# Positions of the late per-chunk work inside the last attention iteration

A Trainium2 kernel in raw Bass, reviewed for correctness before it was run.

## The reference

~~~python
import numpy as np
import jax
import jax.numpy as jnp
def _softmax(x, axis=-1):
    return jax.nn.softmax(x, axis=axis)
def _gelu(x):
    return jax.nn.gelu(x, approximate=True)
def _silu(x):
    return jax.nn.silu(x)
def _sigmoid(x):
    return jax.nn.sigmoid(x)
def _layernorm(x, axis=-1, eps=1e-05):
    m = jnp.mean(x, axis=axis, keepdims=True)
    v = jnp.var(x, axis=axis, keepdims=True)
    return (x - m) / jnp.sqrt(v + eps)
def _scatter_add(tgt, idx, src, axis=0):
    return tgt.at[idx].add(src)
def _segment_sum(src, seg, n):
    return jax.ops.segment_sum(src, seg, n)
kernel_name = 'mk_adaln_d1_jaxref_r8_694864'
def setup_inputs(seed: int=0):
    np.random.seed(seed)
    _w = jnp.asarray
    def _L0_attn_setup():
        import jax, jax.numpy as jnp
        import numpy as np
        HIDDEN = 256
        NUM_HEADS = 16
        HEAD_DIM = HIDDEN // NUM_HEADS
        key = jax.random.key(seed)
        ks = jax.random.split(key, 5)
        B, S, H = (2, 256, HIDDEN)
        qkv_bound = float(np.sqrt(6.0 / (H + 3 * H)))
        out_bound = float(np.sqrt(6.0 / (H + H)))
        return {'x': jax.random.normal(ks[0], (B, S, H), dtype=jnp.float32), 'W_qkv': jax.random.uniform(ks[1], (3 * H, H), minval=-qkv_bound, maxval=qkv_bound, dtype=jnp.float32), 'b_qkv': jnp.zeros((3 * H,), dtype=jnp.float32), 'W_out': jax.random.uniform(ks[2], (H, H), minval=-out_bound, maxval=out_bound, dtype=jnp.float32), 'b_out': jnp.zeros((H,), dtype=jnp.float32)}
    _L0_attn_in = _L0_attn_setup()
    def _L0_ffn_setup():
        import jax, jax.numpy as jnp
        import numpy as np
        H = 256
        I = 176
        E = 16
        G = 4
        TOPK_GROUP = 2
        K = 4
        SI = 2 * I
        SCALE = 1.0
        NORM = True
        B, S = (4, 64)
        def _swiglu(h):
            g, u = jnp.split(h, 2, axis=-1)
            return jax.nn.silu(g) * u
        def _combine_weights(xt, gate_w):
            T = xt.shape[0]
            scores = jax.nn.softmax(xt @ gate_w.T, axis=-1)
            group_scores = scores.reshape(T, G, E // G).max(axis=-1)
            _, gidx = jax.lax.top_k(group_scores, TOPK_GROUP)
            gmask = jnp.zeros((T, G), bool).at[jnp.arange(T)[:, None], gidx].set(True)
            emask = jnp.repeat(gmask, E // G, axis=1)
            masked = jnp.where(emask, scores, 0.0)
            w, eidx = jax.lax.top_k(masked, K)
            if NORM:
                w = w / (w.sum(-1, keepdims=True) + 1e-20)
            w = w * SCALE
            return jnp.zeros((T, E), xt.dtype).at[jnp.arange(T)[:, None], eidx].add(w)
        key = jax.random.key(seed)
        ks = jax.random.split(key, 6)
        sc = lambda fan_in: 1.0 / np.sqrt(fan_in)
        return {'x': jax.random.normal(ks[0], (B, S, H), jnp.float32), 'gate_w': jax.random.normal(ks[1], (E, H), jnp.float32) * sc(H), 'expert_up_w': jax.random.normal(ks[2], (E, 2 * I, H), jnp.float32) * sc(H), 'expert_down_w': jax.random.normal(ks[3], (E, H, I), jnp.float32) * sc(I), 'shared_up_w': jax.random.normal(ks[4], (2 * SI, H), jnp.float32) * sc(H), 'shared_down_w': jax.random.normal(ks[5], (H, SI), jnp.float32) * sc(SI)}
    _L0_ffn_in = _L0_ffn_setup()
    _L0_c = _w((lambda *s: np.random.randn(*s).astype(np.float32) * 0.05)(2, 256))
    _L0_wmod = _w((lambda *s: np.random.randn(*s).astype(np.float32) * 0.05)(256, 6 * 256) * 256 ** (-0.5))
    _d = {'L0_attn_x': _L0_attn_in['x'], 'L0_attn_W_qkv': _L0_attn_in['W_qkv'], 'L0_attn_b_qkv': _L0_attn_in['b_qkv'], 'L0_attn_W_out': _L0_attn_in['W_out'], 'L0_attn_b_out': _L0_attn_in['b_out'], 'L0_ffn_gate_w': _L0_ffn_in['gate_w'], 'L0_ffn_expert_up_w': _L0_ffn_in['expert_up_w'], 'L0_ffn_expert_down_w': _L0_ffn_in['expert_down_w'], 'L0_ffn_shared_up_w': _L0_ffn_in['shared_up_w'], 'L0_ffn_shared_down_w': _L0_ffn_in['shared_down_w'], 'L0_c': _L0_c, 'L0_wmod': _L0_wmod}
    _x0 = _d['L0_attn_x']
    _d['L0_attn_x'] = jax.random.normal(jax.random.fold_in(jax.random.key(seed), 1), (2, 1024, 256), dtype=_x0.dtype)
    del _x0
    return _d
def reference(L0_attn_x, L0_attn_W_qkv, L0_attn_b_qkv, L0_attn_W_out, L0_attn_b_out, L0_ffn_gate_w, L0_ffn_expert_up_w, L0_ffn_expert_down_w, L0_ffn_shared_up_w, L0_ffn_shared_down_w, L0_c, L0_wmod):
    def _L0_attn_ref(x, W_qkv, b_qkv, W_out, b_out):
        import jax, jax.numpy as jnp
        import numpy as np
        HIDDEN = 256
        NUM_HEADS = 16
        HEAD_DIM = HIDDEN // NUM_HEADS
        B, S, H = x.shape
        qkv = x @ W_qkv.T + b_qkv
        q, k, v = jnp.split(qkv, 3, axis=-1)
        def to_heads(t):
            return t.reshape(B, S, NUM_HEADS, HEAD_DIM).transpose(0, 2, 1, 3)
        q, k, v = (to_heads(q), to_heads(k), to_heads(v))
        scale = HEAD_DIM ** (-0.5)
        scores = jnp.einsum('bnqd,bnkd->bnqk', q, k) * scale
        causal = jnp.triu(jnp.ones((S, S), dtype=bool), k=1)
        scores = jnp.where(causal, -jnp.inf, scores)
        attn = jax.nn.softmax(scores, axis=-1)
        out = jnp.einsum('bnqk,bnkd->bnqd', attn, v)
        out = out.transpose(0, 2, 1, 3).reshape(B, S, H)
        return out @ W_out.T + b_out
    def _L0_ffn_ref(x, gate_w, expert_up_w, expert_down_w, shared_up_w, shared_down_w):
        import jax, jax.numpy as jnp
        import numpy as np
        H = 256
        I = 176
        E = 16
        G = 4
        TOPK_GROUP = 2
        K = 4
        SI = 2 * I
        SCALE = 1.0
        NORM = True
        B, S = (4, 64)
        def _swiglu(h):
            g, u = jnp.split(h, 2, axis=-1)
            return jax.nn.silu(g) * u
        def _combine_weights(xt, gate_w):
            T = xt.shape[0]
            scores = jax.nn.softmax(xt @ gate_w.T, axis=-1)
            group_scores = scores.reshape(T, G, E // G).max(axis=-1)
            _, gidx = jax.lax.top_k(group_scores, TOPK_GROUP)
            gmask = jnp.zeros((T, G), bool).at[jnp.arange(T)[:, None], gidx].set(True)
            emask = jnp.repeat(gmask, E // G, axis=1)
            masked = jnp.where(emask, scores, 0.0)
            w, eidx = jax.lax.top_k(masked, K)
            if NORM:
                w = w / (w.sum(-1, keepdims=True) + 1e-20)
            w = w * SCALE
            return jnp.zeros((T, E), xt.dtype).at[jnp.arange(T)[:, None], eidx].add(w)
        Bq, Sq, _ = x.shape
        xt = x.reshape(-1, H)
        cw = _combine_weights(xt, gate_w)
        out = jnp.zeros_like(xt)
        for e in range(E):
            a = _swiglu(xt @ expert_up_w[e].T)
            out = out + cw[:, e:e + 1] * (a @ expert_down_w[e].T)
        out = out + _swiglu(xt @ shared_up_w.T) @ shared_down_w.T
        return out.reshape(Bq, Sq, H)
    x = L0_attn_x
    mod = (_silu(L0_c) @ L0_wmod).reshape(L0_c.shape[0], 6, 1, -1)
    sa, ca, ga, sb, cb, gb = (mod[:, 0], mod[:, 1], mod[:, 2], mod[:, 3], mod[:, 4], mod[:, 5])
    ga = (2 * (ga >= 0) - 1) * jnp.maximum(jnp.abs(ga), 0.25)
    gb = (2 * (gb >= 0) - 1) * jnp.maximum(jnp.abs(gb), 0.25)
    h = _layernorm(x, axis=-1) * (1 + ca) + sa
    x = x + ga * _L0_attn_ref(h, L0_attn_W_qkv, L0_attn_b_qkv, L0_attn_W_out, L0_attn_b_out)
    h = _layernorm(x, axis=-1) * (1 + cb) + sb
    x = x + gb * _L0_ffn_ref(h, L0_ffn_gate_w, L0_ffn_expert_up_w, L0_ffn_expert_down_w, L0_ffn_shared_up_w, L0_ffn_shared_down_w)
    return x
_drawn_inputs = setup_inputs
def setup_inputs(seed=0):
    import zlib
    import numpy as np
    out = dict(_drawn_inputs(seed))
    spreads = {'L0_attn_b_qkv': (0.0, 0.309), 'L0_attn_b_out': (0.0, 0.303)}
    factors = {'L0_attn_W_qkv': 2.676}
    for name, (base, spread) in spreads.items():
        noise = np.random.default_rng([zlib.crc32(name.encode()), seed]).standard_normal(out[name].shape)
        drawn = base * np.exp(spread * noise) if base else spread * noise
        out[name] = jnp.asarray(drawn.astype(out[name].dtype))
    for name, factor in factors.items():
        out[name] = (out[name] * factor).astype(out[name].dtype)
    return out
~~~

## The kernel before

This version passed the check below.

Parts that the change does not touch are left out, as marked.

~~~python
from contextlib import ExitStack
import concourse.bass as bass
from concourse import mybir
F32 = mybir.dt.float32
BF16 = mybir.dt.bfloat16
ALU = mybir.AluOpType
ACT = mybir.ActivationFunctionType
AX = mybir.AxisListType
P = 128
B, S, H = 2, 1024, 256
NH, HD = 16, 16
T = B * S
KH = H // P
NT = T // P
CH = 512
NC = T // CH
TPC = CH // P
HG = 4
NG = NH // HG
NIT = B * NG
KT = S // P
EPS = 1e-5
SCALE = float(HD) ** -0.5
NEG = -1.0e30
F32R = mybir.dt.float32r
NE, EI = 16, 176
NGR, TOPG, TOPK = 4, 2, 4
EPG = NE // NGR
SI = 2 * EI
NSH = -(-SI // P)
NRT = NE * EI // P
NFT = NSH + NRT
WF = 2 * KH * P + H
CWRING = 2
CW_LAG = 4
WRING = 5
AHEAD = 2
assert NFT % WRING == 0 and NRT % CWRING == 0
CW_RUNS = [[(e, max(0, e * EI - i * P), min(P, (e + 1) * EI - i * P))
            for e in range(i * P // EI, ((i + 1) * P - 1) // EI + 1)] for i in range(NRT)]
def cw_count(i):
    return 16 * sum(len(CW_RUNS[k]) for k in range(i % CWRING, i + 1, CWRING))
ROUTE_STEPS = 24
SLOTS = 3
LAST_SLOT = (NIT - 1) % SLOTS
SLOT_ORDER = [i for i in range(SLOTS) if i != LAST_SLOT] + [LAST_SLOT]
EARLY_BYTES = 4 * (4 * KH * CH + 2 * CH + 2 * KH * 2 * H + 2 * KH * H + KH * 6 * H + 4 + H)
LATE_BYTES = 4 * (2 * KH * CH + TPC * H + B * KH * H + KH * NE + NE * NE + NGR * NGR
                  + TPC * (6 + 8 * NE + 3 * NGR + 2 * NGR * NGR + 2 * NE * NE)
                  + (CWRING + 1) * CH)
Q_PARTS = (0, 1, 2, 0, 1, 0)
K_PARTS = (0, 0, 0, 1, 1, 2)
NPR = len(Q_PARTS) * HD
NAUG = NPR + 3
STAGE_DMAS = S // CH + 1
PART_RUNS = (((0, 3, 0), (3, 2, 0), (5, 1, 0)), ((0, 3, 0), (3, 2, 1), (5, 1, 2)))
assert all(Q_PARTS[f + i] == p + i for f, n, p in PART_RUNS[0] for i in range(n))
assert all(K_PARTS[f + i] == p for f, n, p in PART_RUNS[1] for i in range(n))
ROWS = [(i, True, 0, (i + 1) * P) for i in range(TPC)]
for _i in range(TPC, KT):
    ROWS += [(_i, False, 0, CH), (_i, True, CH, (_i + 1) * P - CH)]
STEPS = [(qc, kt) for qc in range(S // CH) for kt in range(TPC * (qc + 1))]
NS = len(STEPS)
UNITS = len(ROWS) * HG
HEADS = NS * HG
EXP = 2
RING = 3
assert UNITS % RING == 0 and HEADS % RING == 0
assert len(ROWS) == NS
def on_diagonal(s):
    qc, kt = STEPS[s]
    return kt >= TPC * qc
EXTRA = 120
PRODUCTS_AFTER = HG - 1
def masked_before(s):
    return sum(HG // 2 for t in range(s) if on_diagonal(t))
NMASK = masked_before(NS)
def interleave():
    unit_cost = [w + 200 for _, _, _, w in ROWS for _ in range(HG)]
    head_cost = [CH - max(0, kt - TPC * qc) * P + EXTRA for qc, kt in STEPS for _ in range(HG)]
    order, u, units, heads = [], 0, 0, 0
    for p in range(HEADS):
        s = p // HG
        order.append(("scores", p))
        heads += head_cost[p]
        while u < UNITS and units * sum(head_cost) < heads * sum(unit_cost):
            order.append(("unit", u))
            units += unit_cost[u]
            u += 1
            if u == HG * TPC:
                order.append(("parts", 0))
        if p % HG == PRODUCTS_AFTER:
            order.append(("products", s - 1))
            if s == 1:
                order.append(("max", 1))
            if s == 3:
                order.append(("out", 1))
            if s == 6:
                order.append(("max", 0))
            if s == 8:
                order.append(("out", 0))
    assert u == UNITS and order.index(("parts", 0)) < order.index(("max", 0))
    return order
ORDER = interleave()
BACK = (7, 4)
LATE_TURN, LATE_ROOT, LATE_TURN2 = (0, 7), 3, 5
M_ORDER = (0, 2, 1, 3)
QK_RING = 3
PER = 3
OVER = PER * (4 * KH + 4)
LN2_STEPS = 2 * TPC + 2
STATS_AT, AGGR_AT, ROOT_AT, NORM_AT = 1, 2, 3, 4
TURN2_AT = (6, 8)
LOGITS_AT = 10
SOFTMAX_AT, EXP_AT, ROUTE_AT = 11, 12, 13
TURNW_AT = NFT - 1
PROJECT = {}
for _c, _f in ((2, 12), (3, 18)):
    PROJECT.update({_f: [("turn", _c, 0)], _f + 1: [("turn", _c, 1)], _f + 2: [("project", _c, 0)],
                    _f + 4: [("project", _c, 1)]})
def LATE_BANK(c, i):
    return i if c < S // CH else 7
def program(nc, x, wqk, bqk, wv, bv, wout, bout, cT, wmod, wgate, wffn, qkd, cwd, out):
    with ExitStack() as ctx:
        scope = [ctx]
        def sb(name, shape, dt):
            return scope[-1].enter_context(nc.sbuf_tensor(name, shape, dt))
        def sem(name):
            return ctx.enter_context(nc.semaphore(name))
        X = sb("X", [P, NT, H], F32)
        Wo = sb("Wo", [P, KH, H], F32)
        Bo = sb("Bo", [P, H], F32)
        cS = sb("cS", [P, KH, B], F32)
        cE = sb("cE", [P, 3, KH, B], F32)
        modT = sb("modT", [P, 10, B], F32)
        gbS, gbN, gbA = (sb(n, [P, KH, B], F32) for n in ("gbS", "gbN", "gbA"))
        gate = sb("gate", [P, B, H], F32)
        gbias = sb("gbias", [P, B, H], F32)
        ident = sb("ident", [P, P], F32)
        identb = sb("identb", [P, P], BF16)
        mask = sb("mask", [P, P], BF16)
        stats = sb("stats", [P, NT, 6], F32)
        mv = sb("mv", [P, NT, 2], F32)
        vare, rvar, rstd = (sb(n, [P, NT], F32) for n in ("vare", "rvar", "rstd"))
        stats2 = sb("stats2", [P, TPC, 6], F32)
        mv2 = sb("mv2", [P, TPC, 2], F32)
        vare2, rvar2, rstd2 = (sb(n, [P, TPC], F32) for n in ("vare2", "rvar2", "rstd2"))
        modC = sb("modC", [P, 6, NC], F32)
        AP = sb("AP", [P, 2, 3, 4, CH], BF16)
        PT = [AP[:, i] for i in range(2)]
        A = AP[:, :, :, :, :].rearrange("p i a m c -> p (i a m c)").bitcast(F32)[:, 0:NIT * CH].rearrange(
            "p (q t n d) -> p q t n d", n=NIT, q=S // CH, t=TPC)
        OT = [sb(f"OT{i}", [P, CH], F32) for i in range(2)]
        mxA = sb("mxA", [P, KT, HG], F32)
        mxB = sb("mxB", [P, TPC, HG], F32)
        mr = sb("mr", [P, HG, TPC], F32)
        MP = sb("MP", [P, 3, HG, TPC], BF16)
        MT = [sb(f"MT{i}", [3 * HG * TPC, P], BF16) for i in range(2)]
        R = sb("R", [P, TPC, HG], F32)
        tick = sb("tick", [P, NMASK], F32)
        early = ctx.enter_context(ExitStack())
        scope.append(early)
        hh = [sb(f"hh{i}", [P, KH, CH], F32R) for i in range(2)]
        hl = [sb(f"hl{i}", [P, KH, CH], F32R) for i in range(2)]
        Rq = [sb(f"Rq{i}", [P, CH], F32) for i in range(2)]
        Wqkh, Wqkl = (sb(n, [P, KH, 2 * H], F32R) for n in ("Wqkh", "Wqkl"))
        Wvh, Wvl = (sb(n, [P, KH, H], F32R) for n in ("Wvh", "Wvl"))
        Wm = sb("Wm", [P, KH, 6 * H], F32)
        Bqk = sb("Bqk", [P, 4], F32)
        Bv = sb("Bv", [P, H], F32)
        scope.pop().close()
        AT = sb("AT", [P, KH, CH], F32)
        xm = sb("xm", [P, TPC, H], F32)
        hv = sb("hv", [P, KH, CH], F32)
        Wog = sb("Wog", [P, B, KH, H], F32)
        Wg = sb("Wg", [P, KH, NE], F32)
        lower = sb("lower", [P, NE, NE], F32)
        lowg = sb("lowg", [P, NGR, NGR], F32)
        cwT = sb("cwT", [NE, CH], F32)
        cwb = [sb(f"cwb{i}", [P, CH], F32) for i in range(CWRING)]
        rt = {name: sb("rt_" + name, [P, TPC] + shape, F32) for name, shape in (
            ("max", []), ("sum", []), ("rec", []), ("logit", [NE]), ("exp", [NE]), ("score", [NE]), ("group", [NGR]),
            ("ggt", [NGR, NGR]), ("geq", [NGR, NGR]), ("grank", [NGR]),
            ("gsel", [NGR]), ("kept", [NE]), ("masked", [NE]), ("gt", [NE, NE]), ("eq", [NE, NE]),
            ("rank", [NE]), ("w", [NE]), ("wsum", []), ("weps", []), ("wrec", []), ("cw", [NE]))}
        pad = EARLY_BYTES - LATE_BYTES
        if pad > 0:
            sb("room", [P, pad // 4], F32)
        scope.append(ctx.enter_context(ExitStack()))
        Vall = sb("Vall", [P, NIT, KT, HG, 32], F32)
        Qs, Ks, Vst = {}, {}, {}
        for i in SLOT_ORDER:
            Qs[i] = sb(f"Qs{i}", [P, S // CH, HG, CH], BF16)
            Ks[i] = sb(f"Ks{i}", [P, HG, S], BF16)
            Vst[i] = sb(f"Vst{i}", [P, KT, HG * 32], F32)
        Pr = [sb(f"Pr{i}", [P, 2, CH], F32) for i in range(4)]
        raw = Qs[2][:, :, :, :].rearrange("p a j c -> p (a j c)").bitcast(F32)
        Wqk = raw[:, 0:KH * 2 * H].rearrange("p (k n) -> p k n", k=KH)
        Wv = raw[:, KH * 2 * H:KH * 3 * H].rearrange("p (k n) -> p k n", k=KH)
        cB = raw[:, KH * 3 * H:KH * 3 * H + KH * B * P].rearrange("p (k b n) -> p k b n", k=KH, b=B)
        xn = [Pr[i][:, :, :].rearrange("p a (t h) -> p (a t) h", h=H) for i in range(2)]
        Fq = [Pr[2 + m // 2][:, m % 2, :] for m in range(4)]
        gsgn, gneg, gabs = (Vst[i][:, 0:KT // 2, :].rearrange("p k (b h) -> p (k b h)", b=1).rearrange(
            "p (b h) -> p b h", b=B) for i in range(3))
        scope.pop().close()
        Wr = [sb(f"Wr{i}", [P, WF], F32) for i in range(WRING)]
        Wh = [sb(f"Wh{i}", [P, WF], F32R) for i in range(WRING)]
        Wl = [sb(f"Wl{i}", [P, WF], F32R) for i in range(WRING)]
        Hh = sb("Hh", [P, NC, KH, CH], F32R)
        Hl = sb("Hl", [P, NC, KH, CH], F32R)
        sg = [sb(f"sg{i}", [P, CH], F32) for i in range(2)]
        su = [sb(f"su{i}", [P, CH], F32) for i in range(2)]
        sw = [sb(f"sw{i}", [P, CH], F32) for i in range(2)]
        ah = [sb(f"ah{i}", [P, CH], F32R) for i in range(2)]
        al = [sb(f"al{i}", [P, CH], F32R) for i in range(2)]
        Ys = sb("Ys", [P, KH, CH], F32)
        allb = [ctx.enter_context(nc.psum_tensor(f"bank{i}", [P, CH], F32))[:, :] for i in range(8)]
        mbank, ebank, pvb, tb = allb[0:RING], allb[RING:2 * RING], allb[6], allb[7]
        x_in = [sem(f"x_in{c}") for c in range(NC)]
        c_in = sem("c_in")
        mod_in = sem("mod_in")
        qk_in = sem("qk_in")
        v_in = sem("v_in")
        w_in = sem("w_in")
        ident_done = sem("ident_done")
        const_done = sem("const_done")
        negc_exp = sem("negc_exp")
        silu_c = sem("silu_c")
        mod_ps = sem("mod_ps")
        mod_read = sem("mod_read")
        gate_ps = sem("gate_ps")
        gate_step = sem("gate_step")
        modC_done = sem("modC_done")
        ln_step = sem("ln_step")
        rstd_done = sem("rstd_done")
        xn_ready = sem("xn_ready")
        xnT_ps = sem("xnT_ps")
        hT_ready = sem("hT_ready")
        hT_low = sem("hT_low")
        wsplit_hi = sem("wsplit_hi")
        wsplit_lo = sem("wsplit_lo")
        qk_ps = sem("qk_ps")
        qk_read = sem("qk_read")
        parts_done = [sem(f"parts_done{i}") for i in range(B)]
        split_step = [sem(f"split_step{i}") for i in range(B)]
        parts_out = [sem(f"parts_out{i}") for i in range(2)]
        v_ps = sem("v_ps")
        v_read = sem("v_read")
        staged_v = [sem(f"staged_v{i}") for i in range(SLOTS)]
        staged = [sem(f"staged{i}") for i in range(SLOTS)]
        m_ps = sem("m_ps")
        m_red = sem("m_red")
        mp_step = sem("mp_step")
        mpT_ps = sem("mpT_ps")
        t_read = sem("t_read")
        aug_in = [[sem(f"aug_in{i}_{h}") for h in range(2)] for i in range(SLOTS)]
        e_ps = sem("e_ps")
        exp_done = sem("exp_done")
        masked = sem("masked")
        pv_done = sem("pv_done")
        xg_ready = sem("xg_ready")
        ot_ready = sem("ot_ready")
        oT_ps = sem("oT_ps")
        rec_done = sem("rec_done")
        aT_ps = sem("aT_ps")
        aT_ready = sem("aT_ready")
        y_ps = sem("y_ps")
        xb_ready = sem("xb_ready")
        wog_done = sem("wog_done")
        x1_ready = sem("x1_ready")
        out_done = sem("out_done")
        fconst = sem("fconst")
        ln2_step = sem("ln2_step")
        rstd2_done = sem("rstd2_done")
        xm_ready = sem("xm_ready")
        wg_in = sem("wg_in")
        x2T_ps = sem("x2T_ps")
        h2_ready = sem("h2_ready")
        h2_hi = sem("h2_hi")
        h2_split = sem("h2_split")
        logit_ps = sem("logit_ps")
        logit_read = sem("logit_read")
        rexp_done = sem("rexp_done")
        route_step = sem("route_step")
        cwT_ps = sem("cwT_ps")
        cwT_ready = sem("cwT_ready")
        w_raw = [sem(f"w_raw{i}") for i in range(WRING)]
        w_hi = sem("w_hi")
        w_lo = sem("w_lo")
        cw_out = sem("cw_out")
        cw_in = [sem(f"cw_in{i}") for i in range(CWRING)]
        silu_done = sem("silu_done")
        u_read = sem("u_read")
        u_ps = sem("u_ps")
        g_ps = sem("g_ps")
        hi_done = sem("hi_done")
        cwb_read = sem("cwb_read")
        a_ready = sem("a_ready")
        down_done = sem("down_done")
        y_read = sem("y_read")
        yT_ps = sem("yT_ps")
        fin_done = sem("fin_done")
        W_DMAS = 3
        N_CONST = 5 + SLOTS
        block = ctx.enter_context(nc.Block())
        def t_event(n, kind):
# ... lines 307 to 554 left out
        def _(act):
# ... lines 556 to 636 left out
            def late(s):
                for c, at in enumerate(LATE_TURN):
                    if s == at:
                        for k in range(KH):
                            copy_out(c, k)
                if s == LATE_ROOT:
                    root(0)
                if s == LATE_TURN2:
                    for k in range(KH):
                        shift(0, k, allb[k])
                if s == LATE_TURN2 + 1:
                    exponential(0)
                if s >= NS - AHEAD:
# ... lines 650 to 1054 left out
        def _(pe):
# ... lines 1056 to 1213 left out
            def late(p):
                s, j = p // HG, p % HG
                if p == 0:
                    pe.wait_ge(m_red, NIT * UNITS)
                for c, at in enumerate(LATE_TURN):
                    if s == at and j < KH:
                        if c and j == 0:
                            pe.wait_ge(route_step, 2)
                        turn_attention(c, j)
                    if s == at + 1:
                        project(c, j // 2, (j % 2,))
                if s == LATE_TURN2 and j < KH:
                    turn2(0, j, allb[j])
                if s == LATE_TURN2 + 1 and j == 0:
                    pe.wait_ge(wg_in, 16)
                    logits(0, allb[0])
# ... lines 1230 to 1360 left out
def kernel(**inputs):
# ... lines 1362 to 1395 left out
    for name, a in arrays.items():
        a = np.ascontiguousarray(a)
        maps["in_" + name] = a
        args.append(nc.dram_tensor("in_" + name, a.shape, mybir.dt.from_np(a.dtype), kind="ExternalInput").ap())
    args.append(nc.dram_tensor("qk_parts", (2, B, H, len(Q_PARTS), S), BF16, kind="Internal").ap())
    args.append(nc.dram_tensor("routing_weights", (NE, T), F32, kind="Internal").ap())
    args.append(nc.dram_tensor("out", (T, H), F32, kind="ExternalOutput").ap())
# ... lines 1403 to 1406 left out
~~~

## The change

During the last attention iteration, PE and ACT also carry batch 0's first steps after attention. These are the turn and output projection of chunks 0 and 1, and chunk 0's second layer norm, turn and router logits. The change starts chunk 0's second turn at step 4 instead of 5 and chunk 1's attention turn at step 6 instead of 7. Logits, exponential and chunk 1's projection follow one step earlier too, so routing and the feed-forward phase can begin sooner.

~~~diff
--- before.py
+++ after.py
@@ -102,9 +102,9 @@
     assert u == UNITS and order.index(("parts", 0)) < order.index(("max", 0))
     return order
 ORDER = interleave()
 BACK = (7, 4)
-LATE_TURN, LATE_ROOT, LATE_TURN2 = (0, 7), 3, 5
+LATE_TURN, LATE_ROOT, LATE_TURN2 = (0, 6), 3, 4
 M_ORDER = (0, 2, 1, 3)
 QK_RING = 3
 PER = 3
 OVER = PER * (4 * KH + 4)
~~~

## The check

The check is the build for the chip, then a run in the instruction-level simulator with its race detector on. The run must end, and the outputs must be finite and agree with the reference within bounds. The ways it can end:

A. it passes
B. a data race: two accesses to the same memory (SBUF, PSUM or DRAM) that nothing orders, a PSUM bank conflict among them
C. a semaphore race: a wait that different increments can meet, or an increment or clear that is not ordered with a wait and can change what the wait sees
D. deadlock or hang: instructions wait on each other for ever, whether the build finds the cycle, the simulator stops, or the run times out
E. NaN or inf turns up in an output or on the way
F. wrong values: finite, but they differ from the reference by more than the check allows
G. a read of memory that was never written or still holds another tile's data, or an access out of bounds
H. the build refuses the kernel: no space, an operand or instruction that the hardware rules do not allow, or a check of the builder such as low-precision accumulation
I. the chip stops the program with an error

## The review, before the run

**What moves.** `STEPS` has 4 + 8 = 12 entries, so `NS` is 12 and the last iteration has 48 heads.
- On PE, `turn2` moves from p=20,21 to p=16,17, and `logits` from p=20+4=24 to p=20.
- The `route_step` wait and `turn_attention(1, j)` move from p=28 to p=24. `project(1, ...)` moves from p=32..35 to p=28..31.
- On ACT, `shift` moves from 5 to 4, `exponential` from 6 to 5 and `copy_out(1, k)` from 7 to 6. `root(0)` stays at 3.

**Relative order.** Both engines issue the late operations in the same sequence as before: root, turn2/shift, logits/exponential, turn 1/copy_out, project. No two now share a step in a new order. Late waits that are absolute counts of their own events keep their meaning.

**Banks.** Late work uses the `mbank` banks, and `LATE_BANK(c, i)` returns `i` for c below 2. The `pe.wait_ge(m_red, NIT * UNITS)` at p=0 frees these banks from the max units.
- Scores stay in banks 3–5, products in 6 and turns of max/out in 7.
- `turn2` reuses banks 0 and 1 after chunk 0's projection. Its data depends on that projection having been read.
- `logits` in bank 0 needs the shifted result, so bank 0 has been read.
- `turn_attention(1, 0)` overwrites the logits only after `pe.wait_ge(route_step, 2)`, which moved with it.

**SBUF.**
- `AT` is single. `copy_out(1, k)` must follow the transposes, which PE issues after `project(0)`; matmuls complete in issue order.
- `A` for chunk 1 belongs to batch 0, iterations 0–3, finished well before iteration 7.
- `hv` and `xm` are written once for chunk 0 here.
- `Hh` chunk 0 sits at byte 46080 of the reused region, over slot 0 (iteration 6). Its last products are issued at s=0 of iteration 7, before p=16. `Hl` chunk 0 lies over slot 2 (iteration 5).
- ACT's `split_weights` still starts at `s >= NS - AHEAD`.

**Deadlock, second wait (p=24).** The producer of `route_step` must reach 2 without needing PE heads from 24 on. Diagonal steps are 0–3 and 8–11, so no mask falls in steps 4–7. `("out", 0)` is at step 8. `("max", 0)` at step 6 prepares a next iteration, which does not exist here. The old wait at p=28 already forced route step 2 ahead of step 8's work, and nothing visible lies between 24 and 28.

**Deadlock, first wait (p=16): least trust.** `turn2` needs `xm`. PE formerly issued `("products", 3)`, which ends query chunk 0, at p=19 and then asked for `xm` at p=20. Now it asks at p=16. If the engine making `rstd2` or `xm` first evacuates bank 6 in its own order, PE waits for `xm` and that engine waits for products(3) for ever.

Part of this can be closed. `root(0)` at ACT step 3 needs the variance. Until root finishes, ACT cannot supply the exponentials that the three-bank score ring needs before p=19. The passing version therefore already has the variance ahead of the evacuation. Only the normalise after root remains uncertain, because its code is not shown. Following root directly is the natural place.

**ACT side.** `shift` at step 4 needs `turn2` at p=16 and 17. The score ring then needs exponentials only up to p=14, already issued. The same pattern held one step later. Exponential at 5 depends on logits at p=20, likewise.

**Numerics, shapes, build.** No operand, size or allocation changes. The constants only choose emission points, and no step number passes 11.

A 0.64, B 0.04, C 0.02, D 0.26, E 0.01, F 0.01, G 0.01, H 0.01, I 0.00

Forecast: A.

## The result

The version passed the check.

## An earlier try

An earlier version of this change deadlocked:

~~~text
DeadlockException: Deadlock detected!
simulate(): machine quiescent with 27 timeline(s) still parked — deadlock:
  core 0 I-1208: parked on SemWait { wait: SyncWait { sync_type: semaphore, id: 154, ant_name: Some("exp_done"), wait_mode: sem_ge_imm, wait_value: Some(740), wait_reg: None }, receive_overhead_ns: 35 }
  core 0 I-1209: parked on DeviceAcquire { device: Engine { engine: Pool, component: WAIT_STAGE }, role: OTHER, parts: DeviceParts { mask: 65535, mode: 0 } }
  core 0 I-1211: parked on DeviceAcquire { device: Engine { engine: Pool, component: WAIT_STAGE }, role: OTHER, parts: DeviceParts { mask: 65535, mode: 0 } }
  core 0 I-1212: parked on DeviceAcquire { device: Engine { engine: Pool, component: WAIT_STAGE }, role: OTHER, parts: DeviceParts { mask: 65535, mode: 0 } }
  core 0 I-1214: parked on DeviceAcquire { device: Engine { engine: Pool, component: WAIT_STAGE }, role: OTHER, parts: DeviceParts { mask: 65535, mode: 0 } }
  core 0 I-1215: parked on DeviceAcquire { device: Engine { engine: Pool, component: WAIT_STAGE }, role: OTHER, parts: DeviceParts { mask: 65535, mode: 0 } }
[cut]
~~~

From that version to this one:

~~~diff
--- before.py
+++ after.py
@@ -97,19 +97,19 @@
                 order.append(("out", 1))
             if s == 6:
                 order.append(("max", 0))
             if s == 8:
                 order.append(("out", 0))
     assert u == UNITS and order.index(("parts", 0)) < order.index(("max", 0))
     return order
 ORDER = interleave()
 BACK = (7, 4)
-LATE_TURN, LATE_ROOT, LATE_TURN2 = (0, 7), 4, 6
+LATE_TURN, LATE_ROOT, LATE_TURN2 = (0, 6), 3, 4
 M_ORDER = (0, 2, 1, 3)
 QK_RING = 3
 PER = 3
 OVER = PER * (4 * KH + 4)
 LN2_STEPS = 2 * TPC + 2
 STATS_AT, AGGR_AT, ROOT_AT, NORM_AT = 1, 2, 3, 4
 TURN2_AT = (6, 8)
 LOGITS_AT = 10
 SOFTMAX_AT, EXP_AT, ROUTE_AT = 11, 12, 13
~~~

## Why

What decides is the order of three emission points in the last iteration: chunk 0's logits, the wait for its routing, and chunk 1's attention turn. On PE, `late(p)` runs its `LATE_TURN` loop first. That loop holds `pe.wait_ge(route_step, 2)` and then `turn_attention(c, j)`. The logits come further down, under `if s == LATE_TURN2 + 1 and j == 0:`.

So the logits must fall in an earlier step than chunk 1's turn: `LATE_TURN2 + 1 < LATE_TURN[1]`.
- Before the change: 6 < 7. It passed.
- This version: 5 < 6. Logits go out at p=20 and the wait comes at p=24, the same four heads of distance as the old 24 and 28. It passed.
- Earlier try, `(0, 7), 4, 6`: both fall in step 7, p=28. It deadlocked.

By the code, in the earlier try at p=28 the waiter is PE at `pe.wait_ge(route_step, 2)`. The holder is `logits(0, allb[0])`, later in the same call on the same engine. Routing chunk 0 starts from those logits, so PE waits for work that it has not yet issued.

ACT has a similar order in step 7. `copy_out(c, k)` stands in the loop at the top of `late(s)`, and `exponential(0)` stands below it under `if s == LATE_TURN2 + 1:`. The copy needs chunk 1's turn, and PE holds that turn back for `route_step`. If `route_step` 2 needs the exponential, ACT's order would close a second cycle. What raises `route_step` is not printed, and `SOFTMAX_AT, EXP_AT, ROUTE_AT = 11, 12, 13` suggests that its first two steps may come before the exponential, so swapping the order on PE alone may have been enough (not run).

The printed trace does not show PE or ACT. Its first line waits for `exp_done` 740, apparently on Pool, whose wait stage the next lines want. If `exp_done` rises by two per head, 740 is 7·96 + 68, which is the 34th head of the last iteration, in step 8. If Pool does the masking, its being starved at step 8 fits a PE stopped at p=28. The rate of `exp_done` is not printed.

The second risk was `turn2` at p=16, before `("products", 3)` at p=19. It would hang if the engine that makes `xm` first had to read that product. The pass shows that nothing on the way to `xm` needs it. The lines that give that order are left out.

Banks: `turn2` writes `allb[j]` and the logits write `allb[0]`. Both follow chunk 0's projection in PE order, as before. Chunk 1's turn comes only after `route_step` 2, and the race detector found no overwrite of logits still to be read. `turn2` and the logits name no bank of `ebank`, which is `allb[RING:2 * RING]`; the bodies of `turn_attention` and `project` are left out.

SBUF: `Hh` begins 46080 bytes into the reused region, so its chunk 0 lies over slot 0. That slot's last products are issued at s=0 of the last iteration, before the turn at p=16 on which the write to `Hh` depends. The Trainium skill's TensorE page says that matmuls complete in program order.

A small slip would break it: `(0, 5), 3, 4` or `(0, 6), 3, 5` puts both points in one step again, which is the earlier try's pattern (neither was run).

Not settled: the earlier try also had `LATE_ROOT` at 4, and no run changes one constant alone. What raises `route_step` is not printed, and no time is shown for any version.

## On a chip

The pass covers this program's order of waits and the accesses that the race detector follows; no run on a chip is shown, and neither is any gain from the earlier start. A bank conflict that slipped through can, by the Trainium skill's PSUM page, end in an error status, in wrong data or in both, so the late reuse of banks 0 and 1 is a place to watch.

## The review in hindsight

The forecast was right. The deciding step was this: "Both engines issue the late operations in the same sequence as before", closed by "No two now share a step in a new order." That is a property in which the passing versions differ from the deadlocked one.

There is one real flaw. The review did not say why sharing a step would be fatal, although the printed code points to it. In PE's `late(p)` the `route_step` wait is coded above `logits(0, allb[0])`. In ACT's `late(s)` `copy_out(c, k)` is coded above `exponential(0)`, which matters only if `route_step` 2 needs the exponential. Written as `LATE_TURN2 + 1 < LATE_TURN[1]`, that would have shown by 5 < 6 that the logits come before the second wait. The review instead said "nothing visible lies between 24 and 28", which compares the new place of the wait with the old one and not with the logits.

"Deadlock, first wait (p=16): least trust" went to `xm`, whose producers are left out. The doubt was reasonable on the printed lines, and the run removed it. It probably accounts for much of the 0.26 given to D.

## What to carry to other kernels

When constants choose the step at which work is emitted, write down which emissions must precede which waits on the same engine, and check the inequality for every new set of numbers. Where two conditions can hold in the same step, the order of the `if` blocks in the code decides. A wait coded above the work that feeds it then hangs the engine, as the earlier try's 7 against 6 + 1 indicates. Make the check on every engine that has its own copy of the schedule.
